# A change to a kernel

A Trainium2 kernel in raw Bass. Each change is traced through the code before it is run; then its result is given, and at the end why.

## The inputs

From the reference program:

~~~python
kernel_name = 'mk_seq_preln_d1_jaxref_r4_c9e25c'
_drawn_inputs = setup_inputs
def setup_inputs(seed: int=0):
    np.random.seed(seed)
    _w = jnp.asarray
    def _L0_attn_setup():
        import jax, jax.numpy as jnp
        import numpy as np
        B, S, D, H, R = (2, 512, 256, 16, 64)
        HD = D // H
        VOCAB = 2 * R + 1
        key = jax.random.key(seed)
        ks = jax.random.split(key, 7)
        s = 0.02
        return {'x': jax.random.normal(ks[0], (B, S, D), jnp.float32), 'W_qkv': jax.random.normal(ks[1], (D, 3 * D), jnp.float32) * s, 'b_qkv': jnp.zeros((3 * D,), jnp.float32), 'W_out': jax.random.normal(ks[2], (D, D), jnp.float32) * s, 'b_out': jnp.zeros((D,), jnp.float32), 'rel_emb_k': jax.random.normal(ks[3], (VOCAB, HD), jnp.float32) * s, 'rel_emb_v': jax.random.normal(ks[4], (VOCAB, HD), jnp.float32) * s}
    _L0_attn_in = _L0_attn_setup()
    def _L0_ffn_setup():
        import jax, jax.numpy as jnp
        import numpy as np
        BLOCK = 16
        _GRID = jnp.array([0.0, 0.5, 1.0, 1.5, 2.0, 3.0, 4.0, 6.0], dtype=jnp.float32)
        _MID = jnp.array([0.25, 0.75, 1.25, 1.75, 2.5, 3.5, 5.0], dtype=jnp.float32)
        def fp4_quant_dequant(x):
            shape = x.shape
            xb = x.reshape(shape[:-1] + (shape[-1] // BLOCK, BLOCK))
            scale = jnp.max(jnp.abs(xb), axis=-1, keepdims=True) / 6.0
            scale = jnp.maximum(scale, jnp.float32(1e-12))
            xn = xb / scale
            idx = jnp.searchsorted(_MID, jnp.abs(xn))
            q = _GRID[idx] * jnp.sign(xn) * scale
            return q.reshape(shape)
        def fp4_linear(x, w):
            xq = fp4_quant_dequant(x)
            wq = fp4_quant_dequant(w)
            return jnp.einsum('bsk,nk->bsn', xq, wq)
        key = jax.random.key(seed)
        k1, k2, k3, k4 = jax.random.split(key, 4)
        H, I = (256, 704)
        x = jax.random.normal(k1, (4, 1024, H), dtype=jnp.float32)
        w_gate = jax.random.normal(k2, (I, H), dtype=jnp.float32) * 0.02
        w_up = jax.random.normal(k3, (I, H), dtype=jnp.float32) * 0.02
        w_down = jax.random.normal(k4, (H, I), dtype=jnp.float32) * 0.02
        return {'x': x, 'w_gate': w_gate, 'w_up': w_up, 'w_down': w_down}
    _L0_ffn_in = _L0_ffn_setup()
    _d = {'L0_attn_x': _L0_attn_in['x'], 'L0_attn_W_qkv': _L0_attn_in['W_qkv'], 'L0_attn_b_qkv': _L0_attn_in['b_qkv'], 'L0_attn_W_out': _L0_attn_in['W_out'], 'L0_attn_b_out': _L0_attn_in['b_out'], 'L0_attn_rel_emb_k': _L0_attn_in['rel_emb_k'], 'L0_attn_rel_emb_v': _L0_attn_in['rel_emb_v'], 'L0_ffn_w_gate': _L0_ffn_in['w_gate'], 'L0_ffn_w_up': _L0_ffn_in['w_up'], 'L0_ffn_w_down': _L0_ffn_in['w_down']}
    _x0 = _d['L0_attn_x']
    _d['L0_attn_x'] = jax.random.normal(jax.random.fold_in(jax.random.key(seed), 1), (2, 2048, 256), dtype=_x0.dtype)
    del _x0
    return _d
def setup_inputs(seed=0):
    import zlib
    import numpy as np
    out = dict(_drawn_inputs(seed))
    spreads = {'L0_attn_b_qkv': (0.0, 0.1), 'L0_attn_b_out': (0.0, 0.1)}
    factors = {'L0_attn_W_qkv': 8.0, 'L0_attn_rel_emb_k': 8.0, 'L0_attn_rel_emb_v': 8.0}
    for name, (base, spread) in spreads.items():
        noise = np.random.default_rng([zlib.crc32(name.encode()), seed]).standard_normal(out[name].shape)
        drawn = base * np.exp(spread * noise) if base else spread * noise
        out[name] = jnp.asarray(drawn.astype(out[name].dtype))
    for name, factor in factors.items():
        out[name] = (out[name] * factor).astype(out[name].dtype)
    return out
~~~

## The kernel

This version passes the check below. Parts that the changes do not touch are left out, as marked.

~~~python
from contextlib import ExitStack
import numpy as np
import concourse.bass as bass
from concourse import mybir
F32, BF16, I32 = mybir.dt.float32, mybir.dt.bfloat16, mybir.dt.int32
ALU = mybir.AluOpType
ACT = mybir.ActivationFunctionType
AX = mybir.AxisListType
P = 128
B, S, D, H, R = 2, 2048, 256, 16, 64
HD = D // H
FFN = 704
QBLK = 16
HG = 4
NG = H // HG
GRP = B * NG
NQ = 512
QB = S // NQ
CH = NQ // P
# ... lines 20 to 24 left out
NR = len(PART_Q) * HD
# ... lines 26 to 30 left out
DREL = 2 * P
# ... lines 32 to 35 left out
def semaphores(nc, ctx, names):
    out = []
    for n in names.split():
        n, _, k = n.partition("*")
        out.append([ctx.enter_context(nc.semaphore(f"{n}{i}")) for i in range(int(k))] if k
                   else ctx.enter_context(nc.semaphore(n)))
    return out
def wait_alone(eng, passed, sem, value):
    eng.wait_ge(sem, value)
    eng.sem_inc(passed, 1)
class Chain:
    def __init__(self, eng, sem, base=0):
        self.eng, self.sem, self.base, self.n = eng, sem, base, 0
# ... lines 49 to 53 left out
    def link(self, ins):
        self.mark(ins)
        self.hold()
def constants(nc, c, rel_k, rel_v, b_qkv, F_d, skew):
    with ExitStack() as ctx:
# ... lines 59 to 65 left out
        relc = ctx.enter_context(nc.sbuf_tensor("relc", [P, 2], F32))
# ... lines 67 to 71 left out
        block = ctx.enter_context(nc.Block())
        last = 2 * R
        @block.gpsimd
        def _(pool):
# ... lines 76 to 92 left out
        def _(sp):
# ... lines 94 to 111 left out
            for e in range(2):
                src = bass.AP(F_d.tensor, F_d[e, P * e:P * e + 1, :].offset, [[HD, P], [1, P * HD]])
                sp.dma_start(c.tv[:, e, :, :].rearrange("p y d -> p (y d)"), src).then_inc(k_toe, 16)
            sp.wait_ge(k_parts, 1)
            for r, p in enumerate(PART_K):
                sp.dma_start(c.rel_rows[16 * r:16 * r + 16, :], prt[:, p, :]).then_inc(k_toe, 16)
# ... lines 118 to 120 left out
        def _(dve):
# ... lines 122 to 126 left out
            dve.sem_inc(k_rel, 1)
# ... lines 128 to 135 left out
            dve.sem_inc(k_parts, 1)
            qb, kb = bcol[:, 0:2], bcol[:, 2:4]
            lo, hi = relc[:, 0:1].broadcast_to([P, 2]), relc[:, 1:2].broadcast_to([P, 2])
            ch.link(v.tensor_scalar(c.bias[:, 0, :], qb, 0.25, None, ALU.mult))
            ch.link(v.tensor_add(c.bias[:, 1, :], kb, hi))
            ch.link(v.tensor_add(c.bias[:, 2, :], kb, lo))
            ch.link(v.memset(c.bias[:, 3, :], 0.0))
            bvh = bv[:].rearrange("p (h d) -> p h d", h=H)
            def wide(x):
                return x[:, None, :].broadcast_to([P, H, HD])
# ... lines 146 to 151 stand in the diff
    NBLK = S // NQ
    sets, of_block = [], []
    for j in range(NBLK):
        n0 = len(sets)
        for ft in range(2):
            sets.append(("q", ft, 3, j * NQ))
        for ft in range(2):
# ... lines 159 to 173 left out
    with ExitStack() as ctx:
        def sb(name, shape, dt=F32):
            return ctx.enter_context(nc.sbuf_tensor(name, shape, dt))
# ... lines 177 to 195 left out
        psT = ctx.enter_context(nc.psum_tensor("psT", [P, 2, NQ], F32))
        psP = ctx.enter_context(nc.psum_tensor("psP", [P, 4, NQ], F32))
        psV = ctx.enter_context(nc.psum_tensor("psV", [P, CH, D], F32))
        block = ctx.enter_context(nc.Block())
# ... lines 200 to 210 left out
        def _(pool):
# ... lines 212 to 216 left out
        def _(sp):
            sp.dma_start(w[:], w_qkv.rearrange("(c p) n -> p c n", p=P)).then_inc(w_in, 16)
            with sp.Fori(0, B) as b:
                for j in range(NBLK):
                    for m in of_block[j]:
                        kind, ft, _, c0 = sets[m]
# ... lines 223 to 225 left out
                    for m in v_of[j]:
                        _, _, r0 = vops[m]
# ... lines 228 to 278 left out
        def _(dve):
# ... lines 280 to 298 left out
            def normalise(n, q):
                dve.wait_ge(ln_std, n + 1)
                v.reciprocal(rstd[:, q], std[:, q]).then_inc(ln_rstd, 1)
                dve.wait_ge(ln_rstd, n + 1)
                for i in range(CH):
                    ins = v.tensor_scalar(xn[:, q, i, :], xt[:, q, i, :], mv[:, q, i, 0:1], rstd[:, q, i:i + 1],
                                          ALU.subtract, ALU.mult)
                ins.then_inc(ln_done, 1)
# ... lines 307 to 309 left out
            def values(b, m, n):
                i, bi, _ = vops[m]
# ... lines 312 to 315 left out
            def step(b, j, more):
# ... lines 317 to 320 left out
                for m in ms:
                    kind, ft, bi, _ = sets[m]
# ... lines 323 to 336 left out
        def _(pe):
# ... lines 338 to 340 left out
            def turn(n, q):
                pe.wait_ge(ln_done, n + 3)
                for cc in range(2):
                    pe.wait_ge(xt_copied, 2 * n + 1 + cc)
                    for i in range(CH):
                        ins = t.transpose(psT[:, cc, i * P:(i + 1) * P], xn[:, q, i, cc * P:(cc + 1) * P], c.ident[:])
                    ins.then_inc(xt_ready, 1)
            def step(b, j, more):
# ... lines 349 to 352 left out
                for bank in range(4):
                    col = (0 if bank < 2 else D) + (bank % 2) * P
                    for cc in range(2):
                        ins = t.matmul(psP[:, bank, :], w[:, cc, col:col + P], xnT[:, q, cc, :], start=(cc == 0), stop=(cc == 1))
                    ins.then_inc(proj_ready, 1)
                pe.wait_ge(v_added, b * NV + v_of[j][0] + 1)
                for i in range(CH):
                    for cc in range(2):
                        ins = t.matmul(psV[:, i, :], xnT[:, q, cc, i * P:(i + 1) * P], w[:, cc, 2 * D:3 * D],
                                       start=(cc == 0), stop=(cc == 1))
                    if i % 2:
                        ins.then_inc(v_ready, 1)
# ... lines 365 to 373 left out
class Dram:
    def __init__(self, nc):
# ... lines 376 to 379 left out
        self.v_far = d("v_far", [GRP, FARW, P])
        self.rel_v = d("rel_v_ext", [2, 3 * P, HD])
        self.skew = d("rel_skew", [(H * P + 1) * SKEW])
        self.ctx = d("ctx_d", [B * KT, P, HG, P])
class Consts:
    def __init__(self, nc, ctx):
        def sb(name, shape, dt=F32):
# ... lines 387 to 392 stand in the diff
        self.rel_rows = sb("rel_rows", [NR, DREL], BF16)
STEPS = 16
BAND_STEPS, MIX_STEPS = 2, 3
EDGES = {0: (0, slice(0, HALF), slice(HALF, P), 0), QB - 1: (1, slice(HALF, P), slice(0, HALF), CH - 1)}
MIXED = [
    [(0, True, 1, 3), (2, True, 3, 1)],
    [(1, True, 2, 2), (3, False, 0, 2)],
    [(4, False, 0, 3), (2, False, 0, 1)],
]
UNITS = 2 * STEPS
VALUE_STEPS = STEPS - BAND_STEPS
LOW_T = KT
VLOW, VHI = 0, 4
# ... lines 406 to 433 stand in the diff
        qs = sb("queries", [NRS, QB, HG, NQ], BF16)
        rel = sb("rel_scores", [P, APAIRS, DREL])
        near = sb("rel_near", [P, APAIRS, 2, P])
        vals = sb("vals", [P, 2, VT, HG, 32])
        probs = sb("probs", [P, 4, 2, NQ])
        band = sb("band_probs", [P, 2, HG, CH, P])
        relp = sb("rel_products", [P, 2, NQ])
# ... lines 441 to 452 stand in the diff
        psM = ctx.enter_context(nc.psum_tensor("psM", [P, NQ], F32))
        block = ctx.enter_context(nc.Block())
        KDMAS, VDMAS = 6, 2
        def group_rows(g):
            return bass.ds(g * HG * HD, HG * HD)
        def edges_before(it, g, qb):
            return 2 * g + (1 if qb == 0 else 2)
        @block.sync
        def _(sp):
            def load_keys(g, par):
                for r, p in enumerate(PART_K):
                    sp.dma_start(keys[16 * r:16 * r + 16, par], dr.k_far[p, group_rows(g), P:FAR]
                                 .rearrange("(h d) c -> d h c", h=HG)).then_inc(keys_in, 16)
            def load_queries(g, qb):
                for r, p in enumerate(PART_Q):
                    sp.dma_start(qs[16 * r:16 * r + 16, qb], dr.q_parts[p, group_rows(g), qb * NQ:(qb + 1) * NQ]
                                 .rearrange("(h d) c -> d h c", h=HG)).then_inc(q_in[qb], 16)
            def load_values(g, qb):
                t = CH * qb
# ... lines 472 to 479 stand in the diff
                    sp.dma_start(near[:, :, e, :], skew_diagonals(dr.skew, e)).then_inc(skew_in, 16)
            def store_shift(qb):
                for r in range(3):
                    sp.dma_start(qs[NR + r:NR + r + 1, qb], shift[:, r, :]).then_inc(shift_in[qb], 16)
# ... lines 484 to 494 stand in the diff
                if not (last and qb >= QB - 2):
                    g2, qb2 = (g, qb + 2) if qb < 2 else (g + 1, qb - 2)
                    load_queries(g2, qb2)
# ... lines 498 to 512 stand in the diff
            load_queries(0, 0)
# ... lines 514 to 527 stand in the diff
            def set_ones(par):
                nc.gpsimd.memset(keys[NR:NRS, par], 1.0).then_inc(ones_set, 1)
                pool.wait_ge(ones_set, par + 1)
            def zero_edge(it, qb):
                e, _, _, u = EDGES[qb]
                gone = slice(0, HALF) if e == 0 else slice(HALF, P)
                wait_alone(pool, passed, skew_in, (it + 1) * 32)
                nc.gpsimd.memset(near[:].rearrange("p (h u) e j -> p h u e j", h=HG)[:, :, u, e, gone], 0.0).then_inc(edge_zeroed, 1)
            def cut_shift(m):
                wait_alone(pool, passed, shift_copied, m + 1)
                p = nc.gpsimd
                p.tensor_copy(shift[:, 0, :], sres[:, 0, :]).then_inc(m_pool, 1)
                wait_alone(pool, passed, m_pool, m * 3 + 1)
                p.tensor_sub(sres[:, 1, :], sres[:, 0, :], shift[:, 0, :]).then_inc(m_pool, 1)
                wait_alone(pool, passed, m_pool, m * 3 + 2)
# ... lines 543 to 553 stand in the diff
                for qb in range(QB):
                    iteration(g, qb)
        @block.tensor
        def _(pe):
            t = nc.tensor
            nc.disable_value_cache = True
            def maxima(g, par, qb):
                first = (g * QB + qb) * ROUND
                for n in range(ROUND):
                    pair, k = divmod(n, APER)
                    h, u = divmod(pair, CH)
                    yield first, n, h, u, k, par
            def max_product(qb, item):
                first, n, h, u, k, par = item
                pe.wait_ge(max_taken, first + n + 1)
                c0 = far_col(KT) + k * NQ
                t.matmul(psA[:, n % 2, :], qs[0:NR, qb, h, u * P:(u + 1) * P], keys[0:NR, par, h, c0:c0 + NQ],
# ... lines 571 to 588 stand in the diff
                        ins = t.matmul(psC[32 * h:32 * h + 32, q0:q0 + k], vals[:, qb % 2, slot, h, :],
                                       probs[:, n % 4, h % 2, o:o + k], start=False, stop=False, skip_group_check=True)
                ins.then_inc(pv_done, 1)
# ... lines 592 to 609 stand in the diff
                    for _ in range(min(k, len(todo))):
                        max_product(*todo.pop(0))
                def start_ahead():
                    assert not todo
                    if ahead:
                        todo.extend(ahead)
                        pe.wait_ge(q_in[qb2], (g2 + 1) * 6 * 16)
# ... lines 617 to 629 stand in the diff
                        else:
                            pe.wait_ge(skew_in, (it + 1) * 32)
                    for u in range(CH):
                        t.matmul(bank[:, u * P:(u + 1) * P], near[:, h * CH + u, e, :], c.ident[:], start=(u == 0), stop=False,
                                 is_transpose=True, skip_group_check=True)
                    if n == 0 and half == 0:
                        pe.wait_ge(shift_in[qb], (g + 1) * 3 * 16)
                    for u in range(CH):
                        c0 = far_col((LOW_T if e == 0 else 1) + CH * qb + u)
# ... lines 639 to 682 stand in the diff
                        src = relp[:, cc % 2, :].rearrange("p (h u q) -> p h u q", h=HG, u=CH)[:, h]
                        out = psC[32 * h:32 * h + 32, :].rearrange("p (u r q) -> p u r q", u=CH, r=4)[:, :, cc, :]
                        t.matmul(out, c.fold[:], src, start=False, stop=False, skip_group_check=True)
                for step in range(STEPS):
# ... lines 687 to 724 stand in the diff
            for item in list(maxima(0, 0, 1))[:AHEAD]:
# ... lines 726 to 738 stand in the diff
            a = nc.scalar
            def copy_context(it):
                act.wait_ge(pv_done, (it + 1) * VALUE_STEPS + 2)
                act.wait_ge(norm_ready, it + 1)
                a.copy(ctxs[:], psC[:]).then_inc(ctx_copied, 1)
# ... lines 744 to 791 stand in the diff
            def take(first, n):
# ... lines 793 to 877 stand in the diff
        o = 0
        for j, low, u, k in MIXED[step - BAND_STEPS]:
            yield o, (VLOW + j if low else VHI + j - 1), (LOW_T if low else 0) + t + j, u * P, k * P
            o += k * P
    else:
        j = step - BAND_STEPS - MIX_STEPS + 5
# ... lines 884 to 891 left out
FT = -(-FFN // P)
FLAST = FFN - (FT - 1) * P
GU = FFN // 2
# ... lines 895 to 900 left out
    link(v.tensor_reduce(scale, blk(x), AX.X, ALU.max, apply_absolute_value=True))
# ... lines 902 to 910 left out
def ffn(nc, c, x, w_out, b_out, w_gate, w_up, w_down, dr, out):
    NT = B * S // P
    with ExitStack() as ctx:
        def sb(name, shape, dt=F32):
            return ctx.enter_context(nc.sbuf_tensor(name, shape, dt))
# ... lines 916 to 943 left out
        hs = sb("f_h_grid", [P, 2, FFN])
# ... lines 945 to 947 left out
        psO = ctx.enter_context(nc.psum_tensor("psO", [P, NQ], F32))
        psD = ctx.enter_context(nc.psum_tensor("psD", [P, NQ], F32))
        psG = ctx.enter_context(nc.psum_tensor("psG", [P, 4, NQ], F32))
        psH = ctx.enter_context(nc.psum_tensor("psH", [P, 2, NQ], F32))
        block = ctx.enter_context(nc.Block())
# ... lines 953 to 1167 left out
                    ops["X"] = x_ops(n + 2, (r + 2) % 4, loads_of(n + 2), True)
# ... lines 1169 to 1195 left out
        def sb(name, shape, dt=F32):
            return ctx.enter_context(nc.sbuf_tensor(name, shape, dt))
# ... lines 1198 to 1206 left out
        block = ctx.enter_context(nc.Block())
# ... lines 1208 to 1279 left out
~~~

## The check

Each version is built for the chip and then run in the instruction-level simulator with its race detector on. The run must end, and the outputs must be finite and agree with the reference within bounds. A version can fail by a data race, a semaphore race, a deadlock, NaN or inf, wrong values, a read of memory that it has not written, or a refusal by the build. The simulator fills memory that was never written with NaN and refuses most reads of bytes that still belong to an earlier tile.

## Change 1, to the kernel above

~~~diff
--- before.py
+++ after.py
@@ -146,6 +146,7 @@
             ch.link(v.tensor_add(c.vbias[:, 0], bvh, wide(rv[:, 1, :])))
             ch.link(v.tensor_add(c.vbias[:, 1], bvh, wide(rv[:, 0, :])))
             dve.wait_ge(k_masks, 3)
+            ch.link(v.tensor_add(c.mask_q[:], c.mask_v[:, 0:4], c.mask_v[:, 4:8]))
             ch.link(v.memset(c.fold[:], 0.0))
             ch.link(v.tensor_reduce(c.fold[:, 0:HD], c.ident[:].rearrange("p (g d) -> p d g", d=HD), AX.X, ALU.add))
 def projections(nc, c, x, w_qkv, dr):
@@ -387,6 +388,7 @@
             return ctx.enter_context(nc.sbuf_tensor(name, shape, dt))
         self.ident = sb("ident", [P, P])
         self.mask_v = sb("mask_v", [P, 8])
+        self.mask_q = sb("mask_q", [P, 4])
         self.sel = sb("sel", [P, P])
         self.fold = sb("fold", [P, 32])
         self.tv = sb("tv", [P, 2, P, HD])
@@ -406,28 +408,41 @@
 VT = 19
 APER = 4
 APAIRS = HG * CH
+ROUND = APAIRS * APER
+RSTEP = 4
+RUNITS = APAIRS // 4
+SEQ = UNITS + RUNITS
+PSTEP = 4
+ORDER = (
+    "SMSMVMSMSMM", "SMSMMSMSMMD", "SMSMVMBSSM", "SMSSMSMVM",
+    "SMSSMSRMVPMP", "SMSSMSRMVFPMP", "SMSSMSRMVFPMP", "SMSSMSRMVFPMP",
+    "SMSSMSMVMF", "SMSSMSVM", "SMSSMSMVM", "SMSSMSVM",
+    "SMSSMSMVM", "SMSSMSVMT", "SMSSMSMVM", "SMSSMSVM",
+)
+RATE = tuple(x.count("M") for x in ORDER)
 ASTEPS = 13
-ROUND = APAIRS * APER
-ARATE = ROUND // STEPS
-AHEAD = (STEPS - ASTEPS) * ARATE
-RBANKS, RSTEP, RMAX_STEP = APAIRS // 2, 3, 8
-PSTEP = 8
-BAND_ORDER = "SMSMVSMSM"
-FAR_ORDER = "SMSSMSMVM"
+AHEAD = sum(RATE[ASTEPS:])
+assert sum(RATE) == ROUND
+def place(n, ends=False):
+    return n if ends else n + min(max(n // 2 - RSTEP, 0), RUNITS)
+def rel_place(k):
+    return 2 * (RSTEP + k) + 2 + k
+def first_of(it):
+    return it * SEQ + RUNITS
 def attention(nc, c, dr):
     with ExitStack() as ctx:
         def sb(name, shape, dt=F32):
             return ctx.enter_context(nc.sbuf_tensor(name, shape, dt))
-        (passed, keys_in, q_in, v_in, skew_out, skew_in, edge_zeroed, shift_in, ones_set, scores_ready,
-         exp_done, pv_done,
-         max_ready, max_taken, m_dve, m_rel, m_pool, shift_copied, negm_ready, pos_ready, sum_ready,
-         turn_ready, rel_ready, rel_copied, rel_max, misc_taken,
+        (passed, keys_in, q_in, v_in, skew_out, skew_in, edge_zeroed, shift_in, ones_set, unit_ready,
+         unit_done, pv_done, band_read, edge_cleared,
+         max_ready, max_taken, m_dve, m_rel, m_pool, shift_copied, negm_ready, pos_ready, den_ready, rden_ready,
+         turn_ready, rel_max, misc_taken,
          shift_ready, ctx_copied,
          norm_ready, ctx_out) = semaphores(
             nc, ctx,
-            "passed keys_in q_in*4 v_in*2 skew_out skew_in edge_zeroed shift_in*4 ones_set scores_ready "
-            "exp_done pv_done max_ready max_taken m_dve m_rel m_pool shift_copied negm_ready pos_ready sum_ready "
-            "turn_ready rel_ready rel_copied rel_max misc_taken "
+            "passed keys_in q_in*4 v_in*2 skew_out skew_in edge_zeroed shift_in*4 ones_set unit_ready "
+            "unit_done pv_done band_read edge_cleared max_ready max_taken m_dve m_rel m_pool shift_copied negm_ready "
+            "pos_ready den_ready rden_ready turn_ready rel_max misc_taken "
             "shift_ready ctx_copied "
             "norm_ready ctx_out")
         keys = sb("keys", [NRS, 2, HG, KW], BF16)
@@ -441,12 +456,12 @@
         amax = sb("amax", [P, APAIRS, APER])
         relm = sb("rel_max_of", [P, APAIRS])
         relm_hi = sb("rel_max_hi", [P, HG])
+        rcol = sb("rden_cols", [P, APAIRS])
         negm = sb("negm", [P, 2, APAIRS])
         shift = sb("shift", [APAIRS, 3, P], BF16)
         sres = sb("shift_res", [APAIRS, 2, P])
         ctxs = sb("ctx_sum", [P, NQ])
         rden = sb("rden", [P, NQ])
-        edge = sb("edge_probs", [P, HG, P])
         psS = ctx.enter_context(nc.psum_tensor("psS", [P, 4, NQ], F32))
         psA = ctx.enter_context(nc.psum_tensor("psA", [P, 2, NQ], F32))
         psC = ctx.enter_context(nc.psum_tensor("psC", [P, NQ], F32))
@@ -472,8 +487,8 @@
                 for slot, k, r0 in ((VLOW, 4, LOW_T + t), (VHI, 15, t + 1)):
                     sp.dma_start(vals[:, qb % 2, slot:slot + k].rearrange("p t h c -> p t (h c)"),
                                  dr.v_far[g, r0 * P:(r0 + k) * P, :].rearrange("(t p) c -> p t c", p=P)).then_inc(v_in[qb % 2], 16)
-            def turn_diagonals(m):
-                wait_alone(sp, passed, rel_copied, (m + 1) * RBANKS)
+            def turn_diagonals(m, turned):
+                wait_alone(sp, passed, unit_done, turned)
                 sp.dma_start(skew_rows(dr.skew)[:, :, 0:DREL], rel[:]).then_inc(skew_out, 16)
                 wait_alone(sp, passed, skew_out, (m + 1) * 16)
                 for e in range(2):
@@ -484,11 +499,11 @@
             def store_context(g, qb):
                 wait_alone(sp, passed, norm_ready, g * QB + qb + 2)
                 sp.dma_start(ctx_rows(g, qb), rden[:].rearrange("p (i t) -> p i t", i=CH)).then_inc(ctx_out, 16)
-            def iteration(g, qb, last):
+            def iteration(g, qb, before=None, last=False):
                 it = g * QB + qb
                 ends = last and qb == QB - 1
                 g1, qb1 = (g + 1, 0) if qb == QB - 1 else (g, qb + 1)
-                wait_alone(sp, passed, scores_ready, it * UNITS + 1)
+                wait_alone(sp, passed, unit_ready, first_of(it) + 1)
                 if qb == 0 and not last:
                     wait_alone(sp, passed, keys_in, (g + 1) * KDMAS * 16)
                     load_keys(g + 1, (g + 1) % 2)
@@ -498,15 +513,12 @@
                 if not ends:
                     wait_alone(sp, passed, pv_done, it * VALUE_STEPS + 2)
                     load_values(g1, qb1)
-                if qb > 0:
-                    store_context(g, qb - 1)
+                if before is not None:
+                    store_context(before, (qb - 1) % QB)
                 if not ends:
-                    wait_alone(sp, passed, scores_ready, it * UNITS + 2 * BAND_STEPS)
-                    turn_diagonals(it + 1)
+                    turn_diagonals(it + 1, first_of(it) + rel_place(RUNITS - 1) + 1 + 2)
                     wait_alone(sp, passed, shift_ready, it + 2)
                     store_shift(qb1)
-                if qb == QB - 1:
-                    store_context(g, qb)
             def ctx_rows(g, qb):
                 b, gg = g // NG, g % NG
                 return dr.ctx[bass.ds(b * KT + qb * CH, CH), :, gg, :].rearrange("i p t -> p i t")
@@ -514,14 +526,19 @@
             load_keys(0, 0)
             load_queries(0, 1)
             load_values(0, 0)
-            turn_diagonals(0)
+            turn_diagonals(0, RUNITS + 2)
             wait_alone(sp, passed, shift_ready, 1)
             store_shift(0)
-            with sp.Fori(0, GRP - 1) as g:
-                for qb in range(QB):
-                    iteration(g, qb, False)
+            iteration(0, 0)
+            with sp.Fori(0, GRP - 2) as g:
+                for qb in range(1, QB):
+                    iteration(g, qb, g)
+                iteration(g + 1, 0, g)
+            for qb in range(1, QB):
+                iteration(GRP - 2, qb, GRP - 2)
             for qb in range(QB):
-                iteration(GRP - 1, qb, True)
+                iteration(GRP - 1, qb, GRP - 1 if qb else GRP - 2, True)
+            store_context(GRP - 1, QB - 1)
             wait_alone(sp, passed, ctx_out, 16 * (GRP * QB + 1))
         @block.gpsimd
         def _(pool):
@@ -543,11 +560,17 @@
                 p.tensor_copy(shift[:, 1, :], sres[:, 1, :]).then_inc(m_pool, 1)
                 wait_alone(pool, passed, m_pool, m * 3 + 3)
                 p.tensor_sub(shift[:, 2, :], sres[:, 1, :], shift[:, 1, :]).then_inc(shift_ready, 1)
+            def clear_edge(it, qb):
+                e, far, _, u = EDGES[qb]
+                wait_alone(pool, passed, band_read, it + 1)
+                nc.gpsimd.memset(band[far, e, :, u, :], 0.0).then_inc(edge_cleared, 1)
             def iteration(g, qb):
                 it = g * QB + qb
                 if qb in EDGES:
                     zero_edge(it, qb)
                 cut_shift(it)
+                if qb in EDGES:
+                    clear_edge(it, qb)
             set_ones(0)
             set_ones(1)
             with pool.Fori(0, GRP) as g:
@@ -571,18 +594,15 @@
                          start=True, stop=True).then_inc(max_ready, 1)
             def misc_base(it):
                 return it * 5 + 1
-            def rel_product(m, qb, i, first_of_all=False):
-                if i > 0:
-                    pe.wait_ge(rel_copied, m * RBANKS + i)
-                elif not first_of_all:
-                    pe.wait_ge(misc_taken, misc_base(m - 1))
-                for half in range(2):
-                    h, u = divmod(2 * i + half, CH)
-                    ins = t.matmul(psM[:, half * DREL:(half + 1) * DREL], qs[0:NR, qb, h, u * P:(u + 1) * P], c.rel_rows[:],
+            def rel_products(m, qb, k, at):
+                pe.wait_ge(unit_done, at + 1)
+                for i in range(4):
+                    bank = psS[:, 2 * (k % 2) + i // 2, :]
+                    ins = t.matmul(bank[:, (i % 2) * DREL:(i % 2 + 1) * DREL], qs[0:NR, qb, k, i * P:(i + 1) * P], c.rel_rows[:],
                                    start=True, stop=True, skip_group_check=True)
-                ins.then_inc(rel_ready, 1)
-            def far_values(g, qb, step):
-                pe.wait_ge(exp_done, (g * QB + qb) * UNITS + 2 * step + 2 + 2)
+                ins.then_inc(unit_ready, 1)
+            def far_values(g, qb, step, ends=False):
+                pe.wait_ge(unit_done, first_of(g * QB + qb) + place(2 * step + 1, ends) + 1 + 2)
                 for o, slot, tile, q0, k in pieces(qb, step):
                     for h in range(HG):
                         n = 2 * step + h // 2
@@ -592,18 +612,27 @@
             def turn_maxima(m):
                 pe.wait_ge(negm_ready, m + 1)
                 t.transpose(psM[0:APAIRS, 0:P], negm[:, 1, :], c.ident[:]).then_inc(turn_ready, 1)
-            def sums(g, qb, last):
+            def denominators(it):
+                pe.wait_ge(ctx_copied, it + 2)
+                for u in range(CH):
+                    ins = t.matmul(psM[:, HG * u:HG * u + HG], ctxs[:, u * P:(u + 1) * P], c.sel[:, 0:P:32],
+                                   start=True, stop=True, skip_group_check=True)
+                ins.then_inc(den_ready, 1)
+            def turn_back(it):
+                pe.wait_ge(misc_taken, misc_base(it) + 5)
+                for u in range(CH):
+                    for h in range(HG):
+                        ins = t.matmul(psM[32 * h:32 * h + 32, u * P:(u + 1) * P],
+                                       rcol[:, HG * u + h:HG * u + h + 1].broadcast_to([P, 32]), c.ident[:],
+                                       start=True, stop=True, skip_group_check=True)
+                ins.then_inc(rden_ready, 1)
+            def iteration(g, par, qb, gp, first=False, last=False):
                 it = g * QB + qb
-                pe.wait_ge(misc_taken, misc_base(it) + 4)
-                if not (last and qb == QB - 1):
-                    pe.wait_ge(shift_copied, it + 2)
-                pe.wait_ge(ctx_copied, it + 2)
-                t.matmul(psM[:], c.sel[:], ctxs[:], start=True, stop=True).then_inc(sum_ready, 1)
-            def iteration(g, par, qb, last):
-                it = g * QB + qb
+                base = first_of(it)
                 ends = last and qb == QB - 1
                 g1, par1, qb1 = (g + 1, 1 - par, 0) if qb == QB - 1 else (g, par, qb + 1)
                 g2, par2, qb2 = (g, par, qb + 2) if qb < 2 else (g + 1, 1 - par, qb - 2)
+                qp = (qb - 1) % QB
                 todo = [] if ends else [(qb1, x) for x in maxima(g1, par1, qb1)][AHEAD:]
                 ahead = [] if last and qb >= QB - 2 else [(qb2, x) for x in maxima(g2, par2, qb2)][:AHEAD]
                 def some(k):
@@ -617,13 +646,13 @@
                         if qb2 == 0:
                             pe.wait_ge(keys_in, (g2 + 1) * KDMAS * 16)
                 def unit_free(n):
-                    pe.wait_ge(exp_done, it * UNITS + n + 1)
+                    pe.wait_ge(unit_done, base + place(n, ends) + 1)
                 def near_half(n, half):
                     e, c2 = divmod(n, 2)
                     if half == 0:
                         unit_free(n)
                     h = 2 * c2 + half
-                    bank = psS[:, 2 * (n % 2) + half, :]
+                    bank = psS[:, 2 * (place(n, ends) % 2) + half, :]
                     if n == 0 and half == 0:
                         if qb in EDGES:
                             pe.wait_ge(edge_zeroed, edges_before(it, g, qb))
@@ -639,44 +668,45 @@
                         ins = t.matmul(bank[:, u * P:(u + 1) * P], keys[:, par, h, c0:c0 + P], qs[:, qb, h, u * P:(u + 1) * P],
                                        start=False, stop=(u == CH - 1), skip_group_check=True)
                     if half == 1:
-                        ins.then_inc(scores_ready, 1)
+                        ins.then_inc(unit_ready, 1)
                 def far_half(n, half):
                     if half == 0:
                         unit_free(n)
                     step = n // 2
                     h = 2 * (n % 2) + half
-                    bank = psS[:, 2 * (n % 2) + half, :]
+                    bank = psS[:, 2 * (place(n, ends) % 2) + half, :]
                     for o, slot, tile, q0, k in pieces(qb, step):
                         ins = t.matmul(bank[:, o:o + k], keys[:, par, h, far_col(tile):far_col(tile) + P],
                                        qs[:, qb, h, q0:q0 + k], start=True, stop=True, skip_group_check=True)
                     if half == 1:
-                        ins.then_inc(scores_ready, 1)
+                        ins.then_inc(unit_ready, 1)
                 def band_values():
                     pe.wait_ge(v_in[qb % 2], (2 * g + qb // 2 + 1) * VDMAS * 16)
-                    pe.wait_ge(exp_done, it * UNITS + 2 * BAND_STEPS + 2)
+                    pe.wait_ge(unit_done, base + 2 * BAND_STEPS + 2)
                     pe.wait_ge(ctx_copied, it + 1)
                     for u in range(CH):
                         for e in range(2):
                             for h in range(HG):
-                                t.matmul(psC[32 * h:32 * h + 32, u * P:(u + 1) * P], vals[:, qb % 2, (VLOW, VHI)[e] + u, h, :],
+                                ins = t.matmul(psC[32 * h:32 * h + 32, u * P:(u + 1) * P], vals[:, qb % 2, (VLOW, VHI)[e] + u, h, :],
                                          band[:, e, h, u, :], start=(u == 0 and e == 0), stop=False, skip_group_check=True)
-                    if qb in EDGES:
-                        e, far, _, u = EDGES[qb]
-                        for h in range(HG):
-                            t.matmul(psC[32 * h:32 * h + 32, u * P:(u + 1) * P], vals[far, qb % 2, (VLOW, VHI)[e] + u, h, :],
-                                     edge[far, h, :], start=False, stop=False, skip_group_check=True)
-                def positions(cc):
-                    pe.wait_ge(misc_taken, misc_base(it) + cc)
-                    if cc == 0 and not ends:
-                        pe.wait_ge(rel_copied, (it + 2) * RBANKS)
-                    for r in range(4):
-                        y = 120 - 8 * (4 * cc + r)
+                    ins.then_inc(band_read, 1)
+                def positions(cc, half):
+                    if half == 0:
+                        pe.wait_ge(misc_taken, misc_base(it) + cc)
+                        if cc == 0:
+                            pe.wait_ge(norm_ready, it + 1)
+                        if cc == 0 and qb in EDGES:
+                            pe.wait_ge(edge_cleared, edges_before(it, g, qb))
+                    for r in range(4 * half, 4 * half + 4):
+                        block = 8 * cc + r
+                        y = P - 4 - 4 * block
                         for e in range(2):
-                            src = band[:, e].rearrange("p h u (r q) -> p (h u) r q", q=8)
-                            ins = t.matmul(psM[:, r * P:(r + 1) * P].rearrange("p (x q) -> p x q", q=8),
-                                           c.tv[:, e, y:y + 8, :].rearrange("p y d -> p (y d)"), src[:, :, 4 * cc + r, :],
-                                           start=(r == 0 and e == 0), stop=(e == 1), skip_group_check=True)
-                    ins.then_inc(pos_ready, 1)
+                            src = band[:, e].rearrange("p h u (r q) -> p (h u) r q", q=4)
+                            ins = t.matmul(psM[64 * e:64 * e + 64, r * 64:(r + 1) * 64].rearrange("p (x q) -> p x q", q=4),
+                                           c.tv[:, e, y:y + 4, :].rearrange("p y d -> p (y d)"), src[:, :, block, :],
+                                           start=True, stop=True, skip_group_check=True)
+                    if half == 1:
+                        ins.then_inc(pos_ready, 1)
                 def fold_positions(cc):
                     pe.wait_ge(misc_taken, misc_base(it) + cc + 1)
                     for h in range(HG):
@@ -687,38 +717,47 @@
                     if step == ASTEPS:
                         start_ahead()
                     score = near_half if step < BAND_STEPS else far_half
-                    rel_step = not ends and RSTEP <= step < RSTEP + RBANKS // 2
-                    half = 0
-                    for kind in (BAND_ORDER if step <= BAND_STEPS else FAR_ORDER):
+                    half, part = 0, 0
+                    for kind in ORDER[step]:
                         if kind == "M":
                             some(1)
                         elif kind == "S":
                             score(2 * step + half // 2, half % 2)
                             half += 1
-                            if rel_step and half % 2 == 0:
-                                rel_product(it + 1, qb1, 2 * (step - RSTEP) + half // 2 - 1)
-                        elif step == 0 and qb > 0:
-                            far_values(g, qb - 1, STEPS - 1)
+                        elif kind == "R":
+                            if not ends:
+                                k = step - RSTEP
+                                rel_products(it + 1, qb1, k, base + rel_place(k))
+                        elif kind == "P":
+                            positions(step - PSTEP, part)
+                            part += 1
+                        elif kind == "F":
+                            fold_positions(step - PSTEP - 1)
+                        elif kind == "D":
+                            if not first:
+                                denominators(it - 1)
+                        elif kind == "B":
+                            if not first:
+                                turn_back(it - 1)
+                        elif kind == "T":
+                            if not ends:
+                                turn_maxima(it + 1)
+                        elif step == 0:
+                            if not first:
+                                far_values(gp, qp, STEPS - 1)
                         elif step == 2:
                             band_values()
-                        elif step > 2:
-                            far_values(g, qb, step - 1)
-                    if step == 1 and qb > 0:
-                        sums(g, qb - 1, False)
-                    if PSTEP <= step < PSTEP + 4:
-                        positions(step - PSTEP)
-                    if PSTEP < step <= PSTEP + 4:
-                        fold_positions(step - PSTEP - 1)
-                    if step == ASTEPS and not ends:
-                        turn_maxima(it + 1)
-                if qb == QB - 1:
-                    far_values(g, qb, STEPS - 1)
-                    sums(g, qb, last)
+                        else:
+                            far_values(g, qb, step - 1, ends)
+                if ends:
+                    far_values(g, qb, STEPS - 1, ends)
+                    denominators(it)
+                    turn_back(it)
             pe.sem_inc(pv_done, 2)
             pe.wait_ge(keys_in, KDMAS * 16)
             pe.wait_ge(q_in[0], 6 * 16)
-            for i in range(RBANKS):
-                rel_product(0, 0, i, True)
+            for k in range(RUNITS):
+                rel_products(0, 0, k, k)
             for item in maxima(0, 0, 0):
                 max_product(0, item)
             pe.wait_ge(q_in[1], 6 * 16)
@@ -726,13 +765,17 @@
                 max_product(1, item)
             turn_maxima(0)
             pe.wait_ge(ones_set, 2)
+            iteration(0, 0, 0, None, first=True)
             with pe.Fori(0, GRP // 2 - 1) as pair:
                 for par in range(2):
-                    for qb in range(QB):
-                        iteration(pair * 2 + par, par, qb, False)
-            for par in range(2):
-                for qb in range(QB):
-                    iteration(GRP - 2 + par, par, qb, par == 1)
+                    g = pair * 2 + par
+                    for qb in range(1, QB):
+                        iteration(g, par, qb, g)
+                    iteration(g + 1, 1 - par, 0, g)
+            for qb in range(1, QB):
+                iteration(GRP - 2, 0, qb, GRP - 2)
+            for qb in range(QB):
+                iteration(GRP - 1, 1, qb, GRP - 1 if qb else GRP - 2, last=True)
             nc.disable_value_cache = False
         @block.scalar
         def _(act):
@@ -744,48 +787,51 @@
             def copy_shift(m):
                 act.wait_ge(turn_ready, m + 1)
                 a.copy(sres[:, 0, :], psM[0:APAIRS, 0:P]).then_inc(shift_copied, 1)
-            def near_exps(qb, n, src):
-                e, c2 = divmod(n, 2)
-                hs = slice(2 * c2, 2 * c2 + 2)
-                if n == 0 and qb in EDGES:
-                    e0, far, _, u = EDGES[qb]
-                    a.mul(band[far, e0, :, u, :], c.tv[far, 0, 0:HG * 8, :].rearrange("p y d -> p (y d)")
-                          .rearrange("p (h q) -> p h q", h=HG), 0.0)
-                if EDGES.get(qb, (None,))[0] == e:
-                    _, far, near_rows, u = EDGES[qb]
-                    us = slice(1, CH) if u == 0 else slice(0, CH - 1)
-                    x = src.rearrange("p h (u q) -> p h u q", u=CH)
-                    a.activation(band[near_rows, e, hs].rearrange("p h u q -> p h (u q)"), src[near_rows], ACT.Exp)
-                    a.activation(band[far, e, hs, us, :], x[far, :, us, :], ACT.Exp)
-                    return a.activation(edge[far, hs, :], x[far, :, u, :], ACT.Exp)
-                return a.activation(band[:, e, hs].rearrange("p h u q -> p h (u q)"), src, ACT.Exp)
-            def iteration(g, qb, last):
+            def copy_rel(m, k, at):
+                if k == 0:
+                    act.wait_ge(skew_out, m * 16)
+                act.wait_ge(rel_max, m * RUNITS)
+                act.wait_ge(unit_ready, at + 1)
+                a.copy(rel[:, 4 * k:4 * k + 4, :].rearrange("p (b x) r -> p b (x r)", b=2),
+                       psS[:, 2 * (k % 2):2 * (k % 2) + 2, :]).then_inc(unit_done, 1)
+            def iteration(g, qb, first=False, last=False):
                 it = g * QB + qb
+                base = first_of(it)
                 ends = last and qb == QB - 1
                 for n in range(UNITS):
                     if n == 2 * ASTEPS + 2 and not ends:
                         copy_shift(it + 1)
-                    if n == 2 and qb > 0:
+                    if n == 2 and not first:
                         copy_context(it - 1)
-                    act.wait_ge(scores_ready, it * UNITS + n + 1)
-                    src = psS[:, 2 * (n % 2):2 * (n % 2) + 2, :]
+                    act.wait_ge(unit_ready, base + place(n, ends) + 1)
+                    src = psS[:, 2 * (place(n, ends) % 2):2 * (place(n, ends) % 2) + 2, :]
                     if n < 2 * BAND_STEPS:
-                        ins = near_exps(qb, n, src)
+                        e, c2 = divmod(n, 2)
+                        ins = a.activation(band[:, e, 2 * c2:2 * c2 + 2].rearrange("p h u q -> p h (u q)"), src, ACT.Exp)
                     else:
                         if n % 2 == 0:
                             act.wait_ge(pv_done, it * VALUE_STEPS + n // 2 - BAND_STEPS + 1)
                         ins = a.activation(probs[:, n % 4], src, ACT.Exp)
-                    ins.then_inc(exp_done, 1)
-                if qb == QB - 1:
+                    ins.then_inc(unit_done, 1)
+                    if n % 2 == 1 and RSTEP <= n // 2 < RSTEP + RUNITS and not ends:
+                        k = n // 2 - RSTEP
+                        copy_rel(it + 1, k, base + rel_place(k))
+                if ends:
                     copy_context(it)
-            act.sem_inc(exp_done, 2)
+            act.sem_inc(unit_done, 2)
             act.sem_inc(ctx_copied, 1)
+            for k in range(RUNITS):
+                copy_rel(0, k, k)
             copy_shift(0)
-            with act.Fori(0, GRP - 1) as g:
-                for qb in range(QB):
-                    iteration(g, qb, False)
+            iteration(0, 0, first=True)
+            with act.Fori(0, GRP - 2) as g:
+                for qb in range(1, QB):
+                    iteration(g, qb)
+                iteration(g + 1, 0)
+            for qb in range(1, QB):
+                iteration(GRP - 2, qb)
             for qb in range(QB):
-                iteration(GRP - 1, qb, True)
+                iteration(GRP - 1, qb, last=True)
         @block.vector
         def _(dve):
             v = nc.vector
@@ -793,85 +839,85 @@
                 dve.wait_ge(max_ready, first + n + 1)
                 pair, k = divmod(n, APER)
                 v.reduce_max(amax[:, pair, k:k + 1], psA[:, n % 2, :], AX.X).then_inc(max_taken, 1)
-            def copy_rel(m, i):
-                dve.wait_ge(rel_ready, m * RBANKS + i + 1)
-                v.tensor_copy(rel[:, 2 * i:2 * i + 2, :], psM[:].rearrange("p (x r) -> p x r", x=2)).then_inc(rel_copied, 1)
-            def rel_maxima(m, qb):
-                dve.wait_ge(rel_copied, (m + 1) * RBANKS)
-                v.tensor_reduce(relm[:], rel[:, :, 0:P], AX.X, ALU.max, negate=True).then_inc(rel_max, 1)
+            def rel_maxima(m, qb, k, at):
+                dve.wait_ge(unit_done, at + 1 + 2)
                 if qb == QB - 1:
-                    hi = rel[:].rearrange("p (h u) r -> p h u r", h=HG)[:, :, CH - 1, P:DREL]
-                    v.tensor_reduce(relm_hi[:], hi, AX.X, ALU.max, negate=True).then_inc(m_rel, 1)
+                    v.tensor_reduce(relm_hi[:, k:k + 1], rel[:, CH * k + CH - 1, P:DREL], AX.X, ALU.max, negate=True).then_inc(m_rel, 1)
+                v.tensor_reduce(relm[:, CH * k:CH * k + CH], rel[:, CH * k:CH * k + CH, 0:P], AX.X, ALU.max,
+                                negate=True).then_inc(rel_max, 1)
             def minus_max(m, g, qb):
                 dve.wait_ge(max_taken, (m + 1) * ROUND + 2)
-                dve.wait_ge(rel_max, m + 1)
+                dve.wait_ge(rel_max, (m + 1) * RUNITS)
                 v.tensor_reduce(negm[:, 0, :], amax[:], AX.X, ALU.max, negate=True).then_inc(m_dve, 1)
                 if qb == QB - 1:
-                    dve.wait_ge(m_rel, 2 * g + 1)
+                    dve.wait_ge(m_rel, 5 * g + 4)
                     top = relm[:].rearrange("p (h u) -> p h u", h=HG)[:, :, CH - 1]
                     v.tensor_tensor(top, top, relm_hi[:], ALU.min).then_inc(m_rel, 1)
-                    dve.wait_ge(m_rel, 2 * g + 2)
+                    dve.wait_ge(m_rel, 5 * g + 5)
                 dve.wait_ge(m_dve, m + 1)
                 v.scalar_tensor_tensor(negm[:, 1, :], relm[:], 0.0, negm[:, 0, :], ALU.min, ALU.add).then_inc(negm_ready, 1)
+            def invert(it):
+                dve.wait_ge(den_ready, it + 1)
+                v.reciprocal(rcol[:], psM[:, 0:APAIRS]).then_inc(misc_taken, 1)
             def normalise(it):
-                dve.wait_ge(sum_ready, it + 1)
+                dve.wait_ge(rden_ready, it + 1)
                 dve.wait_ge(ctx_out, 16 * (it + 1))
-                v.reciprocal(rden[:], psM[:]).then_inc(misc_taken, 1)
-                dve.wait_ge(misc_taken, it * 5 + 6)
-                v.tensor_mul(rden[:], ctxs[:], rden[:]).then_inc(norm_ready, 1)
-            def iteration(g, qb, last):
+                v.tensor_mul(rden[:], ctxs[:], psM[:]).then_inc(norm_ready, 1)
+            def iteration(g, qb, first=False, last=False):
                 it = g * QB + qb
+                base = first_of(it)
                 ends = last and qb == QB - 1
                 g1, qb1 = (g + 1, 0) if qb == QB - 1 else (g, qb + 1)
                 todo = [] if ends else [((it + 1) * ROUND, n) for n in range(AHEAD, ROUND)]
                 ahead = [] if last and qb >= QB - 2 else [((it + 2) * ROUND, n) for n in range(AHEAD)]
                 def mask_positions(cc):
                     dve.wait_ge(pos_ready, it * 4 + cc + 1)
-                    v.tensor_tensor(relp[:, cc % 2, :].rearrange("p (x r q) -> p r x q", r=4, q=8),
-                                    psM[:].rearrange("p (r x q) -> p r x q", r=4, q=8),
-                                    c.mask_v[:, None, None, :].broadcast_to([P, 4, APAIRS, 8]), ALU.mult).then_inc(misc_taken, 1)
+                    v.tensor_tensor(relp[:, cc % 2, :].rearrange("p (x r q) -> p r x q", r=8, q=4),
+                                    psM[:].rearrange("p (r x q) -> p r x q", r=8, q=4),
+                                    c.mask_q[:, None, None, :].broadcast_to([P, 8, APAIRS, 4]), ALU.mult).then_inc(misc_taken, 1)
                 for step in range(STEPS):
-                    if step == RMAX_STEP and not ends:
-                        rel_maxima(it + 1, qb1)
                     if step == ASTEPS:
                         assert not todo
                         if not ends:
                             minus_max(it + 1, g1, qb1)
                             dve.wait_ge(negm_ready, it + 2)
                         todo.extend(ahead)
-                    rel_step = not ends and RSTEP <= step < RSTEP + RBANKS // 2
-                    if step == RSTEP and rel_step:
-                        dve.wait_ge(skew_out, (it + 1) * 16)
-                        dve.wait_ge(rel_max, it + 1)
-                    for k in range(ARATE):
+                    if step == 2 and not first:
+                        invert(it - 1)
+                    if PSTEP < step <= PSTEP + 4:
+                        mask_positions(step - PSTEP - 1)
+                    for k in range(RATE[step]):
                         if todo:
                             take(*todo.pop(0))
-                        if rel_step and k % 2 == 1:
-                            copy_rel(it + 1, 2 * (step - RSTEP) + k // 2)
-                    if step == 1 and qb > 0:
-                        normalise(it - 1)
-                    if PSTEP <= step < PSTEP + 4:
-                        mask_positions(step - PSTEP)
-                if qb == QB - 1:
+                        if step == 3 and k == 0 and not first:
+                            normalise(it - 1)
+                        if RSTEP < step <= RSTEP + RUNITS and k == 2 and not ends:
+                            j = step - RSTEP - 1
+                            rel_maxima(it + 1, qb1, j, base + rel_place(j))
+                if ends:
+                    invert(it)
                     normalise(it)
             dve.sem_inc(max_taken, 2)
             dve.sem_inc(misc_taken, 1)
             dve.sem_inc(ctx_out, 16)
             dve.sem_inc(norm_ready, 1)
-            for i in range(RBANKS):
-                copy_rel(0, i)
+            for k in range(RUNITS):
+                rel_maxima(0, 0, k, k)
             for n in range(ROUND):
                 take(0, n)
-            rel_maxima(0, 0)
             minus_max(0, 0, 0)
             dve.wait_ge(negm_ready, 1)
             for n in range(AHEAD):
                 take(ROUND, n)
-            with dve.Fori(0, GRP - 1) as g:
-                for qb in range(QB):
-                    iteration(g, qb, False)
+            iteration(0, 0, first=True)
+            with dve.Fori(0, GRP - 2) as g:
+                for qb in range(1, QB):
+                    iteration(g, qb)
+                iteration(g + 1, 0)
+            for qb in range(1, QB):
+                iteration(GRP - 2, qb)
             for qb in range(QB):
-                iteration(GRP - 1, qb, True)
+                iteration(GRP - 1, qb, last=True)
 def pieces(qb, step):
     t = CH * qb
     if step < BAND_STEPS + MIX_STEPS:
~~~

### Trace

1. The hunks in order.
 - Constants: adds `c.mask_q` [P,4], built from `mask_v`.
 - Constants of `attention`: `ORDER`, `RATE`, `place`, `rel_place`, `first_of`. Semaphores `unit_ready/unit_done` replace scores/exp; `band_read, edge_cleared, den_ready, rden_ready` are new.
 - Buffers: `rcol` added, `edge` removed.
 - SP: new waits, store order and loop peeling.
 - Pool: `clear_edge` memsets `band`.
 - PE: rel products move from psM to psS; denominators become two small matmul sets; `positions` uses 64-row halves.
 - ACT: copies rel and takes whole-bank exps.
 - DVE: per-head rel maxima, `invert`, new mask.

2. Counts. The M's per row of `ORDER` are 6,6,4,4, 4,4,4,4, 4,3,4,3, 4,3,4,3, which sum to 64 = `ROUND`, so the assert holds. AHEAD = 3+4+3 = 10. Rows 0..12 hold 54 M's, exactly `maxima[AHEAD:]`, so `assert not todo` holds on PE and DVE. Each row has four S's, so two units a step. V occurs in every row except row 1, giving far steps 2..14, with step 15 at the next row 0.

3. Unit numbering. `place(8,9)`=8,9; `rel_place(0)`=10; n=10,11 give 11,12; rel 13; 14,15; rel 16; 17,18; rel 19; n=16 gives 20; n=31 gives 35. That fills 0..35 = SEQ with no collision. `first_of(0)`=4 follows the four prologue rel units. Bases are even; rel places 10,13,16,19 have the parity of k, matching bank `2 * (k % 2)`. In the last iteration `place` is n and rel is skipped on PE, ACT and DVE alike.

4. Does a psS bank get overwritten before it is read? `unit_done` starts at 2 by `act.sem_inc(unit_done, 2)`. A wait for base+place+1 means units through base+place-2 are finished, the last user of that bank pair. `rel_products` uses at+1, the same rule. ACT processes n=9 and then `copy_rel` k=0, the order in which PE runs four S's and then R. ACT waits on `unit_ready` at place+1, set by each unit's last matmul, and the Trainium skill's TensorE page states that matmuls complete in program order.

5. `rel` and its readers. `copy_rel(m)` waits `skew_out` m*16 (the DMA of m-1 has read) and `rel_max` 4m (all DVE reductions of m-1). The `relm_hi` reduction precedes the incrementing one on the FIFO DVE, and `minus_max` separately waits `m_rel` 5g+4: four hi increments plus one `tensor_tensor` per group is 5. `rel_maxima` waits at+3, which is that copy done. SP waits `first_of(it)+19+1+2`, the fourth copy; in the prologue 6 = 4+2. The near tile's PE reads were units 0..3, earlier in `unit_done`.

6. psM through one trip. D writes columns 0..15 after `ctx_copied`. Could ACT still be reading psM for `copy_shift`, now that the `shift_copied` wait is removed? ACT issues `copy_shift(it)` at n=28 of the earlier iteration, and `copy_context` follows it on FIFO ACT; its completion closes this. `invert` waits `den_ready`. `turn_back` waits `misc_base+5`: initial 1, four masks and one invert give 5it+6. `normalise` waits `rden_ready`; `positions(0)` waits `norm_ready` it+1, which counts initial 1 plus it products. `turn_maxima` waits `negm_ready`, produced after the last mask on DVE. No psM phase overlaps another.

7. `ctxs`, `rcol`, `rden`. ACT rewrites `ctxs` only after `norm_ready`. `rcol` is rewritten after the next `den_ready`, behind the previous `turn_back` on PE. `rden` waits `ctx_out` 16(it+1). SP's final total is 16*33: 32 stores plus the initial 16.

8. Is the denominator arithmetic right? `sel[:, 0:P:32]` takes one column per head of the matrix that formerly spread each sum over 32 rows. The output is query by HG*u+h. `turn_back` uses the same column, broadcast to 32 stationary columns, against identity, giving rows 32h..32h+31. All 128 rows and 512 columns are written before `tensor_mul`, which has only one PSUM operand. `start=True` clears bits, not data, and nothing accumulates there. The Trainium skill does not say a zero-step stationary operand is forbidden.

9. Position layout. Each matmul has K=128, M=64 and N=64 into rows 64e and columns 64r. Blocks 0..31 give y from 124 down to 0. Old selection needed y=127-query: 120-8b+(7-q). New selection needs 124-4b+(3-q). If `mask_v` selects row group 7-q, `mask_q` selects groups 7-q and 3-q, namely local row 3-q in each e half. The lines making `mask_v` are left out, but the old y formula requires that orientation. `fold` sums all eight row groups, so it adds both e halves. Per cc, 8×4=32 queries match the unchanged `(u r q)` view with r=4. `mask_q` is written after `k_masks` reaches 3; its producers are not printed.

10. Edge handling. Values now read the full exponentials in `band`; this replaces `edge`. Could Pool clear them too soon or too late? `band_read` follows the last band matmul, and Pool waits it+1. `positions(0,0)` waits `edge_cleared`: 2g+1 for qb=0, 2g+2 for qb=3, exactly one memset each. ACT's next band write waits `unit_ready`, behind those position matmuls in PE order. Middle qb=1,2 have no gap to clear.

11. Deadlock search. DVE `invert` opens step 2 and needs D, at the end of PE step 1; all step-1 maxima were taken already. D needs ACT's copy at n=2, which needs V in PE step 0 and `norm_ready` from older work. B comes in step 2 and `normalise` after the first take of step 3, so PE still has psA's two buffers. DVE masks cc=0 at step 5, after PE's step-4 P's. `rel_maxima(0)` in step 5 needs R from step 4. T needs `minus_max`, before the ahead takes. Pool's `cut_shift(it)` needs an ACT copy from the preceding iteration, then `clear_edge` needs step 2. No cycle appears.

12. Loops. PE runs (0,0), then g=0..5 with (g,1..3),(g+1,0), then (6,1..3) and (7,0..3). Key parity is `1 - par` for g+1. SP, ACT and DVE use the same sequence; Pool's unpeeled loop gives it=0..31. SP keys 1..7 are loaded at g=0..6. `before` gives 6 for (7,0), otherwise its own group, and the last store is explicit. DVE's step-3 and rel hooks sit in rows with at least three iterations.

13. Relp reuse: mask cc waits for `positions(cc)`, issued after `fold(cc-1)`, so the half used by cc-2 is free. SBUF loses 2048 bytes for `edge` and gains 64 for `rcol` plus the small mask.

14. Nothing found reaches a failure. The riskiest new access is Pool clearing `band` between two PE uses; `pe.wait_ge(edge_cleared, edges_before(it, g, qb))` closes it. Residual risk lies in the omitted mask lines and the zero-step stationary operand. The forecast is a pass.

Verdict before the run: it passes the check (chance of passing: 85 in 100).

### Result

The version passed the check. It also gave the right result on a Trainium2 chip.

## Why change 1 passed

A near version deadlocked:

~~~text
DeadlockException: Deadlock detected!
simulate(): machine quiescent with 44 timeline(s) still parked — deadlock:
  core 0 I-22627: parked on SemWait { wait: SyncWait { sync_type: semaphore, id: 157, ant_name: Some("unit_done"), wait_mode: sem_ge_imm, wait_value: Some(1133), wait_reg: None }, receive_overhead_ns: 29 }
  core 0 I-24404: parked on SemWait { wait: SyncWait { sync_type: semaphore, id: 156, ant_name: Some("unit_ready"), wait_mode: sem_ge_imm, wait_value: Some(1132), wait_reg: None }, receive_overhead_ns: 4 }
[cut]
~~~

From that version to this one (the hunks that bear on the fault; 4 others are left out):

~~~diff
--- before.py
+++ after.py
@@ -424,6 +424,6 @@
 AHEAD = sum(RATE[ASTEPS:])
 assert sum(RATE) == ROUND
-def place(n):
-    return n + min(max(n // 2 - RSTEP, 0), RUNITS)
+def place(n, ends=False):
+    return n if ends else n + min(max(n // 2 - RSTEP, 0), RUNITS)
 def rel_place(k):
     return 2 * (RSTEP + k) + 2 + k
@@ -647,5 +647,5 @@
                             pe.wait_ge(keys_in, (g2 + 1) * KDMAS * 16)
                 def unit_free(n):
-                    pe.wait_ge(unit_done, base + place(n) + 1)
+                    pe.wait_ge(unit_done, base + place(n, ends) + 1)
                 def near_half(n, half):
                     e, c2 = divmod(n, 2)
@@ -804,6 +804,6 @@
                     if n == 2 and not first:
                         copy_context(it - 1)
-                    act.wait_ge(unit_ready, base + place(n) + 1)
-                    src = psS[:, 2 * (place(n) % 2):2 * (place(n) % 2) + 2, :]
+                    act.wait_ge(unit_ready, base + place(n, ends) + 1)
+                    src = psS[:, 2 * (place(n, ends) % 2):2 * (place(n, ends) % 2) + 2, :]
                     if n < 2 * BAND_STEPS:
                         e, c2 = divmod(n, 2)
~~~

The easiest place to break is the last iteration, it = 31, where `ends` is true. The shared unit counters then skip the four rel units, because `rel_products` and `copy_rel` are both guarded by `not ends`. The rule comes from the code: a wait value may count only increments that some instruction makes. The keeping line is `return n if ends else n + min(max(n // 2 - RSTEP, 0), RUNITS)`.

The near version always left gaps. `first_of(31)` is 31·36+4 = 1120. After units n=0..9, `unit_done` is 2+1120+10 = 1132. PE's `unit_free(10)` wants 1120+11+1 = 1132 and passes, so unit 10 raises `unit_ready` to 1131. ACT's wait for n=10 wants 1132, and PE's `unit_free(11)` wants 1133. These are exactly the two parked waits that the message prints before its cut: `unit_done` at 1133 and `unit_ready` at 1132. Each side needs the rel unit that nobody issues.

In this version the same waits for n=10 are 1131 on both sides, and `unit_free(11)` is 1132. The bank pair follows `place(n, ends) % 2` on PE and ACT alike. The version passed the check and gave the right result on a chip.

The trace in hindsight. Step 3 decided it: it noted that in the last iteration "`place` is n and rel is skipped on PE, ACT and DVE alike", and the first half of that is what the near version lacked, though step 14 named another access as riskiest.

Step 12 is false at "otherwise its own group": `iteration(g + 1, 0, g)` passes the preceding group for (1,0) to (6,0), and (0,0) passes None. The code's stores stay right.

Step 9 rested on left-out `mask_v` lines, inferred from the old y formula. Step 8 left the zero-step stationary operand open; the passing check and chip run settle both doubts for this kernel.

To carry over. When units of several kinds share one counter and a last iteration skips one kind, recompute the producer's and consumer's wait values and bank parity for that iteration from the increments that are really issued.
